# A change to a kernel

A Trainium2 kernel in raw Bass. Each change is traced through the code before it is run; then its result is given, and at the end why.

## The inputs

From the reference program:

~~~python
kernel_name = 'mk_seq_preln_d2_jaxref_r8_bd11f4'
~~~

The reference program's inputs, by name, type and shape:

~~~text
L0_attn_x: float32 [4, 256, 256]
L0_attn_Wqkv: float32 [256, 384]
L0_attn_bqkv: float32 [384]
L0_attn_Wout: float32 [256, 256]
L0_attn_bout: float32 [256]
L0_ffn_gate_w: float32 [32, 256]
L0_ffn_Wg: float32 [32, 256, 96]
L0_ffn_Wu: float32 [32, 256, 96]
L0_ffn_Wd: float32 [32, 96, 256]
L0_ffn_cWg: float32 [16, 256, 128]
L0_ffn_cWu: float32 [16, 256, 128]
L0_ffn_cWd: float32 [16, 128, 256]
L1_attn_w_in: float32 [256, 256]
L1_attn_b_in: float32 [256]
L1_attn_fm_in_w: float32 [1024, 256]
L1_attn_fm_conv_w: float32 [512, 4]
L1_attn_fm_conv_b: float32 [512]
L1_attn_fm_xproj_w: float32 [160, 512]
L1_attn_fm_dt_w: float32 [512, 128]
L1_attn_fm_dt_b: float32 [512]
L1_attn_fm_A_log: float32 [512, 16]
L1_attn_fm_D: float32 [512]
L1_attn_fm_out_w: float32 [256, 512]
L1_attn_bm_in_w: float32 [1024, 256]
L1_attn_bm_conv_w: float32 [512, 4]
L1_attn_bm_conv_b: float32 [512]
L1_attn_bm_xproj_w: float32 [160, 512]
L1_attn_bm_dt_w: float32 [512, 128]
L1_attn_bm_dt_b: float32 [512]
L1_attn_bm_A_log: float32 [512, 16]
L1_attn_bm_D: float32 [512]
L1_attn_bm_out_w: float32 [256, 512]
L1_attn_ln_g: float32 [256]
L1_attn_ln_b: float32 [256]
L1_attn_w_out: float32 [256, 256]
L1_attn_b_out: float32 [256]
L1_ffn_lut: float32 [16]
L1_ffn_gate_idx: int32 [688, 256]
L1_ffn_up_idx: int32 [688, 256]
L1_ffn_down_idx: int32 [256, 688]
~~~

## The kernel

This version passes the check below. Parts that the changes do not touch are left out, as marked.

~~~python
from contextlib import ExitStack
import numpy as np
import concourse.bass as bass
from concourse import mybir
ALU = mybir.AluOpType
ACT = mybir.ActivationFunctionType
AX = mybir.AxisListType
F32 = mybir.dt.float32
F32R = mybir.dt.float32r
U32 = mybir.dt.uint32
I32 = mybir.dt.int32
BF16 = mybir.dt.bfloat16
P = 128
D = 256
KC = D // P
NSEQ, SEQ = 4, 256
T = NSEQ * SEQ
NB = T // P
HALF = 512
NH = T // HALF
# ... lines 21 to 26 left out
NEXP, TOPK, INTER = 32, 4, 96
NCH, CINTER = 16, 128
SMALL = 0.05
NPAIR = NEXP // 2
OVER = T * TOPK // P - 1
TILES = NEXP + OVER
BOTH = 2 * (INTER + CINTER)
SHIFT = 2 * INTER
PW = SHIFT + BOTH
PAIR_W = KC * PW + 3 * D
OVER_W = KC * BOTH + 2 * D
PSLOTS, OSLOTS = 12, 16
XROW = D + 2 * NEXP
# ... lines 40 to 45 stand in the diff
PADC = DCONV - 1
SEGC = SEQ + 2 * PADC
SEGS = SEQ + 1
FI = 688
FB = [(m * P, min(P, FI - m * P)) for m in range((FI + P - 1) // P)]
LUT = 16
FM, UP = FB[-1][0], P // 2
BW = UP + FB[-1][1]
LUTW = KC * (2 * FM + BW) + len(FB) * D
LCH = 865
assert LUTK * LCH >= LUTW
START = 5
class Core:
# ... lines 59 to 63 left out
    def counters(self, prefix, names, by):
        found = [self.sem(prefix + n) for n in names.split()]
# ... lines 66 to 79 left out
    def over(self, name, shape, under, dt=F32, skip=0):
        assert skip + np.prod(shape[1:]) * 4 <= self.size[under.name] and self.size[under.name] % 32 == 0
        return self.nc.alloc_sbuf_tensor_at(name, shape, dt, offset=self.at[under.name] + skip)
    def sb_twice(self, ctx, name, shape, over, over_shape):
# ... lines 84 to 86 left out
        return under, self.nc.alloc_sbuf_tensor_at(over, over_shape, F32R, offset=self.nc.sbuf_base - size)
# ... lines 88 to 91 left out
def keep_awake(e, g, bank, times):
    for _ in range(times):
        e.matmul(bank.rearrange("p (a q) -> p a q", q=P), g.ident[:, :],
                 g.ident[:, :].unsqueeze(1).broadcast_to([P, HALF // P, P]), start=True, stop=True)
def constants(c, g):
    nc = c.nc
    s_set, s_const = c.sem("s_set"), c.sem("s_const")
    with nc.Block() as block:
        @block.gpsimd
        def _(e):
            e.memset(g.ident[:, :], 0.0).then_inc(s_set, 1)
# ... lines 103 to 106 left out
            e.affine_select(out=g.ident[:, :], in_=g.ident[:, :], compare_op=ALU.not_equal, fill=1.0,
                            base=0, pattern=[[-1, P]], channel_multiplier=1).then_inc(s_const, 1)
            e.wait_ge(s_const, 3)
def layernorm(c, g, name, src, feat, loads=None, beside=None, xn=None, table=None):
    nc = c.nc
    sem = lambda n: c.sem(f"{name}_{n}")
    s_stat, s_aggr, s_var, s_sd, s_r, s_xn, s_tp, s_ev = map(sem, "stat aggr var sd r xn tp ev".split())
    with ExitStack() as ctx:
        stats = c.sb(ctx, name + "_stats", [P, NB, 6])
        mv = c.sb(ctx, name + "_mv", [P, NB, 2])
        sm = c.sb(ctx, name + "_sm", [P, 5, NB])
        xn = c.sb(ctx, name + "_xn", [P, NB, D]) if xn is None else xn
        ps = c.ps(ctx, name + "_ps", [P, KC, T])
        var, sd, r, q = (sm[:, i, :] for i in range(4))
        with nc.Block() as block:
# ... lines 122 to 126 left out
            def _(e):
# ... lines 128 to 131 left out
                for n in range(NB):
                    e.wait_ge(s_stat, n + 1)
                    e.bn_aggr(mv[:, n, :], stats[:, n, :]).then_inc(s_aggr, 1)
                e.wait_ge(s_aggr, NB)
                e.tensor_scalar(var, mv[:, :, 1], EPS, None, ALU.add).then_inc(s_var, 1)
                e.wait_ge(s_sd, 1)
                e.reciprocal(r, sd).then_inc(s_r, 1)
                e.wait_ge(s_r, 1)
                e.tensor_tensor(q, r, r, ALU.mult).then_inc(s_r, 1)
                e.wait_ge(s_r, 2)
                e.tensor_tensor(q, q, var, ALU.mult).then_inc(s_r, 1)
                e.wait_ge(s_r, 3)
                e.tensor_scalar(q, q, -0.5, 1.5, ALU.mult, ALU.add).then_inc(s_r, 1)
                e.wait_ge(s_r, 4)
                e.tensor_tensor(r, r, q, ALU.mult).then_inc(s_r, 1)
                e.wait_ge(s_r, 5)
                for n in range(NB):
                    e.tensor_scalar(xn[:, n, :], src[:, n, :], mv[:, n, 0:1], r[:, n:n + 1],
                                    ALU.subtract, ALU.mult).then_inc(s_xn, 1)
                e.wait_ge(s_tp, NB * KC)
                e.tensor_copy(feat[:, 1, :], ps[:, 1, :]).then_inc(s_ev, 1)
            @block.scalar
            def _(e):
                e.wait_ge(s_var, 1)
                e.activation(sd, var, ACT.Sqrt).then_inc(s_sd, 1)
                if table:
                    e.preload_act_table_set(table)
                e.wait_ge(s_tp, NB)
                e.activation(feat[:, 0, :], ps[:, 0, :], ACT.Copy).then_inc(s_ev, 1)
            @block.tensor
            def _(e):
                for k in range(KC):
                    for n in range(NB):
                        e.wait_ge(s_xn, n + 1)
                        e.transpose(ps[:, k, n * P:(n + 1) * P], xn[:, n, k * P:(k + 1) * P],
                                    g.ident[:, :]).then_inc(s_tp, 1)
def attention(c, g, wt, beside):
    nc = c.nc
    sem = c.sem
    s_k, s_q, s_v, s_kh, s_kl, s_qh, s_ql, s_z, s_se, s_ma, s_pk, s_ea, s_ed, s_xb = map(
        sem, [f"at_{n}" for n in "k q v kh kl qh ql z se ma pk ea ed xb".split()])
# ... lines 173 to 176 left out
    s_ex, s_oe, s_pa = c.counters("at_", "ex oe pa", nc.scalar)
# ... lines 178 to 180 left out
    with ExitStack() as ctx:
        qs = c.sb(ctx, "qs", [P, PAIRS, HJ, T], F32R)
        kk = c.sb(ctx, "kk", [P, PAIRS, 2, T], F32R)
        v = c.sb(ctx, "v", [P, NB, KV])
        qh, ql = (c.sb(ctx, n, [P, KC, T], F32R) for n in ("qh", "ql"))
        kh, kl = (c.sb(ctx, n, [KV, T], F32R) for n in ("kh", "kl"))
        vT = c.sb(ctx, "vT", [P, T])
        selq = c.sb(ctx, "selq", [P, 2, KC * PAIRS, P], F32R)
        selk = c.sb(ctx, "selk", [KV, 2, PAIRS, P], F32R)
        only = c.sb(ctx, "only", [P, 2])
# ... lines 191 to 205 left out
        FIRST = len(pieces) // NH
# ... lines 207 to 211 left out
        bank = [t % 4 if t < FIRST + 8 else 1 for t in range(len(pieces))]
# ... lines 213 to 235 left out
        with nc.Block() as block:
# ... lines 237 to 240 left out
            def _(e):
# ... lines 242 to 256 left out
                e.tensor_tensor(g.x[:, :, :], g.x[:, :, :],
                                wt.bout[:, :].unsqueeze(1).broadcast_to([P, NB, D]), ALU.add).then_inc(s_xb, 1)
# ... lines 259 to 282 left out
                def step(b, i):
# ... lines 284 to 291 left out
            def _(e):
# ... lines 293 to 329 left out
                def scores(n, u, s):
# ... lines 331 to 333 left out
                    e.wait_ge(s_ex, START + n - 1)
# ... lines 335 to 371 left out
                def step(b, i):
# ... lines 373 to 388 left out
                all_steps(e, step)
            @block.vector
            def _(e):
                def unpack(t):
                    what, at = pieces[t][0], BANKS[bank[t]]
# ... lines 394 to 408 left out
                e.scalar_tensor_tensor(kl[:, :], kps, wt.bkv[0:KV, 0:1], kh[:, :].bitcast(F32), ALU.add,
                                       ALU.subtract).then_inc(s_kl, 1)
                for i in range(KC):
                    e.wait_ge(s_qh, i + 1)
                    e.scalar_tensor_tensor(ql[:, i, :], qps[i], wt.bq[:, i:i + 1], qh[:, i, :].bitcast(F32), ALU.add,
                                           ALU.subtract).then_inc(s_ql, 1)
# ... lines 415 to 420 left out
                def inverse(n, u, s):
                    e.wait_ge(s_ex, START + n + 1)
                    e.reciprocal(ri[:, u, :], rs[:, u, :]).then_inc(s_ri, 1)
                def copy_out(n, u, s):
                    e.wait_ge(s_pt, START + n + 1)
                    e.wait_ge(s_pv, START + n - 1)
                    kbs = slice(0, QB - u % 2)
                    e.tensor_copy(pT[:, u % 2, kbs, :, :], tps[:, kbs, :, :]).then_inc(s_pe, 1)
                def residual(q, qb):
                    e.wait_ge(s_op, START + q + 1)
                    xs = g.x[:, bass.ds(q, 1), :].rearrange("p a d -> p (a d)")
                    e.tensor_tensor(xs, mps[:, 0:D], xs, ALU.add).then_inc(s_x, 1)
                    e.wait_ge(s_x, START + q + 1)
                    e.bn_stats(g.stats[:, bass.ds(q, 1), :].rearrange("p a d -> p (a d)"), xs).then_inc(s_bn, 1)
                def step(b, i):
# ... lines 436 to 445 left out
                all_steps(e, step)
            @block.scalar
            def _(e):
                def unpack(t):
                    what, at = pieces[t][0], BANKS[bank[t]]
# ... lines 451 to 453 left out
                    if what == "k":
                        _, p, h = pieces[t]
                        for a in range(2):
                            i = e.activation(kk[:, p, a, half(h)], at, ACT.Copy, scale=only[:, a:a + 1])
                        i.then_inc(s_ea, 1)
                    elif what == "v":
                        e.activation(v[:, :, :], at.rearrange("p (n w) -> p n w", n=NB), ACT.Copy).then_inc(s_ea, 1)
                    else:
                        _, p, h, j = pieces[t]
                        e.activation(qs[:, p, j, half(h)], at, ACT.Copy).then_inc(s_ea, 1)
# ... lines 464 to 474 left out
                def second_copy(n, u, s):
                    if u % 2:
                        e.wait_ge(s_pt, START + n + 1)
                        e.wait_ge(s_pv, START + n - 1)
                        e.activation(pT[:, u % 2, 1, :, :], tps[:, 1, :, :], ACT.Copy).then_inc(s_pa, 1)
                def exps(n, u, s):
# ... lines 481 to 486 left out
                    a.then_inc(s_ex, 1)
                def heads_out(q, qb):
                    e.wait_ge(s_pv, START + (q + 1) * HJ)
                    e.wait_ge(s_op, START + q - 1)
                    e.activation(oT[:, qb, :, :].rearrange("p k t -> p (k t)"), ops[:, 0:HP * P],
                                 ACT.Copy).then_inc(s_oe, 1)
                def step(b, i):
# ... lines 494 to 497 left out
                    if at := unit(b, i, SCORES):
                        exps(*at)
                    if at := block_end(b, i, VALUES):
                        heads_out(*at)
                all_steps(e, step)
HIGH = 3.0e38
ROWS_SKIP, W_SKIP = 68160, 8192
# ... lines 505 to 513 stand in the diff
    s_xs = sem("xs_out")
    s_wp2 = [sem(f"ex_wp{i}") for i in range(PSLOTS)]
    s_wo2 = [sem(f"ex_wo{i}") for i in range(OSLOTS)]
    XG = 6
    s_xg = [sem(f"ex_xg{i}") for i in range(XG)]
    s_sc = g.scattered
    s_pl = sem("sl_pl")
    s_z, lut_in, s_lf = sem("ex_z"), sem("ex_lut_in"), sem("ex_lf")
    s_tx, s_xc, s_gu, s_si, s_wm, s_ws, s_a, s_ta, s_ac, s_d, s_yc = map(
        sem, [f"ex_{n}" for n in "tx xc gu si wm ws a ta ac d yc".split()])
    s_eqt, s_leq, s_ad = sem("sl_eqt"), sem("lut_eq"), sem("lut_ad")
    wring = c.sb(ctx, "wring", [P, PSLOTS * PAIR_W])
    lt = c.sb(ctx, "lt", [P, 2, LCH + 3])
    eq = c.sb(ctx, "eq", [P, 4, LCH + 3], BF16)
    lut_i = c.over("lut_i", [P, LUTW], wring, I32, skip=4 * (PSLOTS - 8) * PAIR_W)
    lut_n = c.sb(ctx, "lut_n", [P, LUTK * LCH + 3], BF16)
    xnw = c.sb(ctx, "xnw", [P, NB, XROW])
    mv, sm = c.sb(ctx, "ln2_mv", [P, NB, 2]), c.sb(ctx, "ln2_sm", [P, 4, NB])
    var, sd, r, q = (sm[:, i, :] for i in range(4))
    taken = (PSLOTS - 5) * PAIR_W * 4
    def temporary(name, shape, dt=F32):
        nonlocal taken
        made = c.over(name, shape, wring, dt, skip=taken)
        taken += 4 * int(np.prod(shape[1:]))
        return made
    lg, rest = (temporary(n, [P, NB, NEXP + TOPK]) for n in ("lg", "rest"))
# ... lines 540 to 546 stand in the diff
    at_tile = c.sb(ctx, "at_tile", [P, NB, TOPK, TILES + 1])
    tile_of = temporary("tile_of", [P, NB, TOPK, TILES + 1], F32R)
    plane = temporary("plane", [P, TOPK, TILES + 1])
    far, tsum, spare = (temporary(n, [P, TILES + 1]) for n in ("far", "tsum", "spare"))
    apart = c.over("apart", [P, TOPK, P], lt, skip=4 * T)
    cnt = temporary("cnt", [P, NEXP, 7])
    nfl, ovb, dd = (temporary(n, [P, NEXP]) for n in ("nfl", "ovb", "dd"))
    ones, iop = (c.sb(ctx, n, [P, P]) for n in ("ones", "iop"))
    tri2, ones2 = (c.sb(ctx, n, [P, P], BF16) for n in ("tri2", "ones2"))
    mask2 = c.sb(ctx, "mask2", [P, NB, NEXP], BF16)
    iot, ioe, ioo = c.sb(ctx, "iot", [P, TILES + 1]), c.sb(ctx, "ioe", [P, NEXP]), c.sb(ctx, "ioo", [P, OVER])
    ioh = c.sb(ctx, "ioh", [P, 7])
    e1, e2 = c.sb(ctx, "e1c", [P, NEXP]), c.sb(ctx, "e2c", [P, NEXP])
# ... lines 560 to 563 left out
    cmp = c.over("cmp", [P, OVER, NEXP], lt)
    li, ri = (c.sb(ctx, n, [P, TILES + 1], I32) for n in ("li", "yi"))
    iod = c.sb(ctx, "iod", [P, TOPK + TILES + 1])
    gw, mean, off = c.sb(ctx, "gw", [P, KC, D]), c.sb(ctx, "mean", [P, P]), c.sb(ctx, "off", [P, KC, P])
    xg = c.sb(ctx, "xg", [P, XG, XROW])
    xT = c.sb(ctx, "xT", [P, 2, D])
    si = c.sb(ctx, "si", [P, 2, INTER + CINTER])
    wm, ws = c.sb(ctx, "wm", [P, 2, 2, NEXP]), c.sb(ctx, "wsc", [P, 2, 2])
    a = c.over("a", [P, 2, 2, P], g.feat)
# ... lines 573 to 581 stand in the diff
    rows = [P, TOPK, NB // NH, D]
    g.rows_at, g.w_at = c.at[wring.name] + ROWS_SKIP, c.at[wring.name] + W_SKIP
    g.rows0 = c.over("rows_sum0", rows, wring, skip=ROWS_SKIP)
    g.wh = c.over("wh_in", [P, KC, 2 * DI], wring, F32R, skip=W_SKIP)
    g.wl = c.over("wl_in", [P, KC, 2 * DI], wring, F32R, skip=W_SKIP + 8 * KC * DI)
    win = c.over("win_raw", [P, KC, 2 * DI], wring, skip=4 * 4 * PAIR_W)
    def over_at(i):
# ... lines 589 to 617 left out
    def load_rows(e, parts):
        for i in range(TILES - YB, TILES):
            e.wait_ge(s_sc[i % YB], 16 * (i // YB + 1))
        for j in parts:
            e.dma_start(g.rows0[:, j, :, :], dram["ys"][j * ROWS:j * ROWS + HALF, :]
                        .rearrange("(n p) d -> p n d", p=P)).then_inc(g.rows_in[j], 16)
    with nc.Block() as block:
# ... lines 625 to 649 left out
            load_rows(e, range(TOPK // 2))
        @block.scalar
        def _(e):
            e.wait_ge(s_var, 1)
            e.activation(sd, var, ACT.Sqrt).then_inc(s_sd, 1)
            e.preload_act_table_set("exp_and_others")
            for b in range(NB // 2):
# ... lines 657 to 665 stand in the diff
            for k in range(KC):
                e.activation(off[:, k, :], mean[:, :], ACT.Identity, scale=wt.ln[:, 1, k:k + 1]).then_inc(s_of, 1)
            e.wait_ge(s_sh, 1)
# ... lines 669 to 675 stand in the diff
                for n in some:
                    e.wait_ge(s_eqt, n + 1)
                    e.activation(tile_of[:, n, :, :], at_tile[:, n, :, :], ACT.Identity,
                                 scale=tokm[:, n:n + 1]).then_inc(s_bv, 1)
            for i, n in enumerate(range(NB - BY_ACT, NB)):
                if i:
                    by_token(range(NB // 2 - 1))
# ... lines 683 to 690 left out
            for k in range(LUTK):
                w = min((k + 1) * LCH, LUTW)
                e.activation(lut_n[:, k * LCH:w], lut_i[:, k * LCH:w], ACT.Copy).then_inc(s_lf, 1)
            def copy_x(t):
# ... lines 695 to 697 left out
                e.activation(xT[:, t % 2, :], xps[:, t % 2, 0:D], ACT.Copy).then_inc(s_xc, 1)
            def silu(t):
# ... lines 700 to 702 left out
                if second(t):
                    e.activation(si[:, t % 2, INTER:], gups[:, t % 2, 0:CINTER], ACT.Silu)
                    e.activation(si[:, t % 2, 0:INTER], gups[:, t % 2, BOTH - INTER:BOTH], ACT.Silu).then_inc(s_si, 1)
                else:
                    e.activation(si[:, t % 2, :], gups[:, t % 2, INTER:SHIFT + CINTER], ACT.Silu).then_inc(s_si, 1)
            def copy_a(t):
# ... lines 709 to 711 left out
                e.activation(aT[:, t % 2, :, :].rearrange("p k t -> p (k t)"), aps[:, t % 2, 0:2 * P],
                             ACT.Copy).then_inc(s_ac, 1)
            def copy_y(t):
# ... lines 715 to 717 left out
                e.activation(y[:, t % YB, :], yps[:, t % 2, 0:D], ACT.Copy).then_inc(s_yc, 1)
# ... lines 719 to 731 left out
        def _(e):
            for n in range(NB):
                e.bn_aggr(mv[:, n, :], g.stats[:, n, :]).then_inc(s_aggr, 1)
            e.wait_ge(s_aggr, NB)
            e.tensor_scalar(var, mv[:, :, 1], EPS, None, ALU.add).then_inc(s_var, 1)
            e.wait_ge(s_sd, 1)
            e.reciprocal(r, sd).then_inc(s_r, 1)
            e.wait_ge(s_r, 1)
            e.tensor_tensor(q, r, r, ALU.mult).then_inc(s_r, 1)
            e.wait_ge(s_r, 2)
            e.tensor_tensor(q, q, var, ALU.mult).then_inc(s_r, 1)
            e.wait_ge(s_r, 3)
            e.tensor_scalar(q, q, -0.5, 1.5, ALU.mult, ALU.add).then_inc(s_r, 1)
# ... lines 745 to 761 stand in the diff
            for n in range(NB):
                e.match_replace(rest[:, n, :], m8[:, n, :], lg[:, n, :], -HIGH).then_inc(s_mr, 1)
            e.wait_ge(s_mr, NB)
            e.tensor_scalar(mask2[:, :, :], rest[:, :, 0:NEXP], -HIGH, None, ALU.is_equal).then_inc(s_mk, 1)
            e.wait_ge(s_ex, 1)
            e.scalar_tensor_tensor(me[:, :, :], rest[:, :, 0:NEXP], -HIGH, xp[:, :, :], ALU.is_equal,
# ... lines 768 to 787 stand in the diff
            e.tensor_tensor_scan(ovend[:, :], ones[:, 0:NEXP], nfl[:, :], 0.0, ALU.mult, ALU.add).then_inc(s_sl, 1)
            e.wait_ge(s_sl, 3)
            e.tensor_tensor(ovb[:, :], ovend[:, :], nfl[:, :], ALU.subtract).then_inc(s_sl, 1)
            e.wait_ge(s_sl, 4)
            e.scalar_tensor_tensor(dd[:, :], ovb[:, :], float(P), e2[:, :], ALU.mult, ALU.add).then_inc(s_sl, 1)
            e.wait_ge(s_sl, 5)
            e.scalar_tensor_tensor(t1[:, :, :], rps[:, 0:NB, :], float(P), dd[:, :].unsqueeze(1)
                                   .broadcast_to([P, NB, NEXP]), ALU.is_ge, ALU.mult).then_inc(s_sl, 1)
            e.wait_ge(s_sl, 6)
            e.tensor_tensor(t1[:, :, :], rps[:, 0:NB, :], t1[:, :, :], ALU.add).then_inc(s_sl, 1)
            e.wait_ge(s_sl, 7)
            e.tensor_tensor(t2[:, :, :], t1[:, :, :], mask2[:, :, :], ALU.mult).then_inc(s_sl, 1)
            e.wait_ge(s_sl, 8)
            e.wait_ge(s_cc, 1)
            e.tensor_tensor(key[:, :, :], t2[:, :, :], e1m[:, :, :], ALU.add).then_inc(s_sl, 1)
            e.wait_ge(s_sl, 9)
            for n in range(NB):
                e.max(v8[:, n, :], key[:, n, :]).then_inc(s_sl, 1)
            e.wait_ge(s_sl, 17)
            e.tensor_scalar(slot[:, :, :], v8[:, :, 0:TOPK], 1.0, None, ALU.subtract).then_inc(s_sl, 1)
            e.wait_ge(s_sl, 18)
            e.tensor_scalar(slot[:, :, :], slot[:, :, :], P - 1, None, ALU.bitwise_and).then_inc(s_sl, 1)
            e.wait_ge(s_sl, 19)
            e.tensor_copy(lane[:, :, :], slot[:, :, :]).then_inc(s_sl, 1)
            e.wait_ge(s_sl, 20)
            e.scalar_tensor_tensor(tl[:, :, :], v8[:, :, 0:TOPK], 1.0, lane[:, :, :], ALU.subtract,
                                   ALU.subtract).then_inc(s_sl, 1)
            e.tensor_scalar(lneg[:, :, :], lane[:, :, :], -1.0, None, ALU.mult).then_inc(s_va, 1)
            e.wait_ge(s_sl, 21)
            for n in range(NB):
                if n < NB - BY_ACT:
                    e.tensor_tensor(place_of[:, n, :, :], iop[:, :].unsqueeze(1).broadcast_to([P, TOPK, P]),
                                    lane[:, n, :].unsqueeze(2).broadcast_to([P, TOPK, P]), ALU.is_equal).then_inc(s_av, 1)
                wide = [P, TOPK, TILES + 1]
                e.tensor_tensor(at_tile[:, n, :, :], iot[:, :].unsqueeze(1).broadcast_to(wide),
                                tl[:, n, :].unsqueeze(2).broadcast_to(wide), ALU.is_equal).then_inc(s_eqt, 1)
# ... lines 824 to 829 left out
            e.scalar_tensor_tensor(li[:, :], tsum[:, :], float(T), far[:, :], ALU.add, ALU.add).then_inc(s_li, 1)
            e.wait_ge(s_pl, 1)
            e.tensor_tensor(plane[:, :, :], plane[:, :, :], iod[:, 0:TOPK].unsqueeze(2).broadcast_to([P, TOPK, TILES + 1]),
# ... lines 833 to 841 left out
            e.wait_ge(s_wp, 1)
            e.tensor_tensor(wt.w_out[:, :, :], gw[:, :, :], wps[:, 0:1, :].broadcast_to([P, KC, D]),
                            ALU.subtract).then_inc(s_wo, 1)
            e.scalar_tensor_tensor(wt.b_out[:, :], wps[:, 1, :], float(D), wt.b_out[:, :], ALU.mult,
                                   ALU.add).then_inc(s_wo, 1)
            e.tensor_tensor(cmp[:, :, :], ovend[:, :].unsqueeze(1).broadcast_to([P, OVER, NEXP]),
                            ioo[:, :].unsqueeze(2).broadcast_to([P, OVER, NEXP]), ALU.is_le).then_inc(s_ox, 1)
# ... lines 849 to 854 left out
            e.tensor_tensor(own[:, :, :], ioe[:, :].unsqueeze(1).broadcast_to([P, OVER, NEXP]),
                            ovx[:, :].unsqueeze(2).broadcast_to([P, OVER, NEXP]), ALU.is_equal).then_inc(s_eq, 1)
            def chosen(t):
# ... lines 858 to 863 left out
                e.tensor_tensor(wm[:, b, :, :], xg[:, t % XG, D:].rearrange("p (a e) -> p a e", a=2),
                                own[:, i, :].unsqueeze(1).broadcast_to([P, 2, NEXP]), ALU.mult).then_inc(s_wm, 1)
                e.wait_ge(s_wm, i + 1)
                e.tensor_reduce(ws[:, b, :], wm[:, b, :, :], AX.X, ALU.add).then_inc(s_ws, 1)
            def hidden(t):
# ... lines 869 to 881 left out
                e.scalar_tensor_tensor(a[:, b, 0, 0:INTER], gups[:, b, ul:ul + INTER], w1, si[:, b, 0:INTER],
                                       ALU.mult, ALU.mult)
                e.scalar_tensor_tensor(a[:, b, 1, :], gups[:, b, us:us + CINTER], w2, si[:, b, INTER:],
# ... lines 885 to 923 left out
            for i, p in enumerate(WPARTS):
                e.wait_ge(g.s_wh, i + 1)
                e.tensor_tensor(g.wl[:, :, p], win[:, :, p], g.wh[:, :, p].bitcast(F32), ALU.subtract).then_inc(g.s_wl, 1)
        @block.gpsimd
        def _(e):
            small = dict(allow_small_or_imprecise_dtypes=True)
            e.memset(lg[:, :, NEXP:], HIGH).then_inc(s_pad, 1)
            e.memset(mean[:, :], 1.0 / D).then_inc(s_1d, 1)
            e.memset(ones[:, :], 1.0).then_inc(s_k1, 1)
            e.wait_ge(s_k1, 1)
            e.tensor_copy(ones2[:, :], ones[:, :]).then_inc(s_k1, 1)
            e.affine_select(out=iop[:, :], in_=ones[:, :], compare_op=ALU.is_gt, fill=0.0, base=0, pattern=[[1, P]],
                            channel_multiplier=-1).then_inc(s_k1, 1)
            e.wait_ge(s_k1, 3)
            e.tensor_copy(tri2[:, :], iop[:, :]).then_inc(s_k1, 1)
            e.wait_ge(s_k1, 4)
            e.iota(e1[:, :], [[P, NEXP]], base=1, channel_multiplier=0, **small).then_inc(s_k1, 1)
            e.iota(e2[:, :], [[-P, NEXP]], base=(NEXP - 1) * P, channel_multiplier=0, **small).then_inc(s_k1, 1)
            e.iota(ioh[:, :], [[P, 7]], base=P, channel_multiplier=0, **small).then_inc(s_k1, 1)
            e.iota(iop[:, :], [[1, P]], base=0, channel_multiplier=0, **small).then_inc(s_k1, 1)
            e.iota(iot[:, :], [[P, TILES + 1]], base=0, channel_multiplier=0, **small).then_inc(s_k1, 1)
            e.iota(tokm[:, :], [[P, NB]], base=-T, channel_multiplier=1, **small).then_inc(s_k1, 1)
            e.iota(iod[:, :], [[0, (TOPK + TILES + 1) // YB], [ROWS, YB]], base=0, channel_multiplier=0, **small).then_inc(s_k1, 1)
            e.iota(lastrow[:, :], [[1, 1]], base=0, channel_multiplier=1, **small).then_inc(s_k1, 1)
# ... lines 948 to 959 stand in the diff
                    e.wait_ge(s_a, t - XG + 1)
                e.indirect_dma_start(xg[:, t % XG, :], None, dram["xs"],
                                     bass.IndirectOffsetOnAxis(ap=li[:, t:t + 1], axis=0)).then_inc(s_xg[t % XG], 16)
            def scatter(t):
                e.wait_ge(s_yc, t + 1)
                if t == 0:
                    e.wait_ge(s_ri, 1)
# ... lines 967 to 971 left out
                if s + XG < TILES:
                    gather(s + XG)
                if 0 <= s - 3:
                    scatter(s - 3)
            e.memset(wm[:, 0, 0, 0:1], 0.0)
        @block.tensor
        def _(e):
# ... lines 979 to 1009 stand in the diff
            e.matmul(rps[:, 1:, :], ones2[:, :], mask2[:, 0, :].unsqueeze(1).broadcast_to([P, NB, NEXP]), start=True,
                     stop=False, skip_group_check=True)
            e.matmul(rps[:, 1:NB, :], tri2[:, :], mask2[:, 1:, :], start=False, stop=False, skip_group_check=True)
            for n in range(1, NB):
# ... lines 1014 to 1022 stand in the diff
                else:
                    e.wait_ge(s_ap, 2 * TOPK * (n - NB + BY_ACT + 1))
                e.wait_ge(s_bv, n + 1)
                for j in range(TOPK):
                    mm = e.matmul(sps[:, j, :], place_of[:, n, j, :], tile_of[:, n, j, :], start=n + j == 0,
                                  stop=n == NB - 1 and j == TOPK - 1, skip_group_check=True)
            mm.then_inc(s_ls, 1)
            keep_awake(e, g, gups[:, 1, :], 4)
            def turn_x(t):
# ... lines 1032 to 1034 left out
                for k in range(KC):
                    mm = e.transpose(xps[:, t % 2, k * P:(k + 1) * P], xg[:, t % XG, k * P:(k + 1) * P], g.ident[:, :])
                mm.then_inc(s_tx, 1)
            def gate_up(t):
# ... lines 1039 to 1044 left out
                for k in range(KC):
                    mm = e.matmul(gups[:, t % 2, 0:BOTH], xT[:, t % 2, k * P:(k + 1) * P], both[k], start=k == 0,
                                  stop=k == KC - 1)
                mm.then_inc(s_gu, 1)
            def turn_a(t):
# ... lines 1050 to 1052 left out
                for k in range(2):
                    mm = e.transpose(aps[:, t % 2, k * P:(k + 1) * P], a[:, t % 2, k, :], g.ident[:, :])
# ... lines 1055 to 1077 left out
NHS = HALF // SEQ
# ... lines 1079 to 1082 left out
BROWS, CROWS = 3, 5
# ... lines 1084 to 1089 left out
LPARTS = [slice(i * LUTW // 8, (i + 1) * LUTW // 8) for i in range(8)]
WPARTS = [slice(i * D, (i + 1) * D) for i in range(2 * DI // D)]
# ... lines 1092 to 1096 left out
class Side:
    def __init__(self, program):
        self.program, self.due = program, -1
    def advance(self, step):
        while self.due <= step:
# ... lines 1102 to 1136 left out
def dt_weights(e, dram, dr, sc):
    e.dma_start(sc.xp[:, :, :], dram[dr + "_xproj_wT"].rearrange("(k p) n -> p k n", p=P)).then_inc(sc.xp_in, 16)
    e.dma_start(sc.dtw[:, :], dram[dr + "_dt_wT"]).then_inc(sc.xp_in, 16)
def mamba(c, g, dram, wt, ws, acc, hh, hl, xn, sc, first_weights):
    nc = c.nc
    sem = lambda n: c.sem("mb_" + n)
    by_seq = lambda ap: ap.rearrange("p (b s) -> p b s", s=SEQ)
    s_ys = g.rows_in + [sem(f"ys{i}") for i in range(TOPK)]
    s_yx = [sem(f"yx{h}") for h in range(NH)]
    s_st, s_ag, s_va, s_sd, s_in1, s_xn, s_tp, s_ft = map(sem, "st ag va sd in1 xn tp ft".split())
    s_in, s_h, s_hh, s_hl, s_wp = map(sem, "in h hh hl wp".split())
    s_wh, s_wl = g.s_wh, g.s_wl
    s_pad, s_A, s_dg, s_res, s_lh, s_ll = map(sem, "pad A dg res lh ll".split())
    s_x, s_raw, s_c, s_cv, s_z, s_zc, s_xi, s_sz = map(sem, "x raw c cv z zc xi sz".split())
    s_tap, s_cs = sem("tap"), sem("cs")
    s_nt = sem("nt")
    s_xb, s_bcc, s_bc, s_xl, s_lr, s_dm, s_ab, s_e1, s_ln, s_mx, s_dt, s_dtc, s_u = map(
        sem, "xb bcc bc xl lr dm ab e1 ln mx dt dtc u".split())
    s_uf, s_s0 = sem("uf"), sem("s0")
    s_rb, s_rc = ([sem(f"row_{n}{i}") for i in range(w)] for n, w in (("b", BROWS), ("c", CROWS)))
    s_dd, s_yt, s_yb = map(sem, "dd yt yb".split())
    s_da, s_ub, s_sc, s_hv, s_hp, s_av, s_ap, s_sk, s_g, s_om, s_oa = map(
        sem, "da ub sc hv hp av ap sk g om oa".split())
    xi, sz, dt, u, raw, e1 = sc.xi, sc.sz, sc.dt, sc.u, sc.raw, sc.e1
    RB, RC, uB, hS, hV, hP = sc.RB, sc.RC, sc.uB, sc.hS, sc.hV, sc.hP
    with ExitStack() as ctx:
        ya = [c.ps(ctx, f"ya{i}", [P, HALF]) for i in range(2)]
# ... lines 1164 to 1172 left out
        HB = NB // NH
        mv, sm = c.sb(ctx, "ln3_mv", [P, NB, 2]), c.sb(ctx, "ln3_sm", [P, 4, NB])
# ... lines 1175 to 1196 left out
        def conv_tensor(e, k, m):
# ... lines 1198 to 1200 left out
            for t in range(PADC):
# ... lines 1202 to 1204 left out
                mm = e.matmul(S1[:, :], sc.dg[:, m, t, :], raw[:, m % 2, :, o:o + SEQ], start=False, stop=t == PADC - 1,
                              skip_group_check=True)
            mm.then_inc(s_c, 1)
        def project_tensor(e, k):
            e.wait_ge(s_wl, len(WPARTS) * (k // 2 + 1))
            e.wait_ge(s_hl, KC * min(k + 1, NH))
# ... lines 1211 to 1291 left out
        def sum_tensor(e, k, d):
            e.wait_ge(s_mx, DB * k + d + 1)
            e.wait_ge(s_ln, DB * k + d + 1)
            e.matmul(DTB[d][:, :], g.ident[:, :], u[:, d, :], start=False, stop=True,
                     skip_group_check=True).then_inc(s_dt, 1)
# ... lines 1297 to 1311 left out
        def last_out_tensor(e):
# ... lines 1313 to 1316 left out
            for m in range(KC):
                for q in range(2):
                    e.matmul(LB[m][:, :], sc.wo[:, q, m * P:(m + 1) * P], sz[:, k % 2, q, :], start=q == 0, stop=False,
                             skip_group_check=True)
# ... lines 1321 to 1399 left out
        def skip(e, pair, b):
# ... lines 1401 to 1408 left out
            if pair == LASTPAIR:
                mm = e.matmul(ya[b][:, :], sc.dgd[:, d, :], xi[:, seg % 2, d, :], start=True, stop=False,
                              skip_group_check=True)
            else:
                for q in range(HALF // P):
                    at = slice(q * P, (q + 1) * P)
                    mm = e.matmul(ya[b][:, at], xi[:, seg % 2, d, at], sc.dgd[:, d, :], start=q == 0, stop=False,
                                  skip_group_check=True)
# ... lines 1417 to 1703 left out
        with nc.Block() as block:
# ... lines 1705 to 1850 left out
            def _(e):
# ... lines 1852 to 1859 left out
                def gate(pair, b):
# ... lines 1861 to 1885 left out
                def normal(h):
                    var, sd, r, q = (sm[:, i, h * HB:(h + 1) * HB] for i in range(4))
# ... lines 1888 to 2053 left out
def finish(c, g, out, wt, acc, lh, ll):
    nc = c.nc
    sem = lambda n: c.sem("fo_" + n)
    s_t, s_z, s_bs, s_ag, s_va, s_ln, s_r, s_nw, s_x, s_xn, s_tp, s_hi, s_lo = map(
        sem, "t z bs ag va ln r nw x xn tp hi lo".split())
    s_g, s_u, s_si, s_a, s_ah, s_al, s_y, s_xo, s_o = map(sem, "g u si a ah al y xo o".split())
    M, HB = len(FB), NB // NH
# ... lines 2061 to 2064 left out
    with ExitStack() as ctx:
        (gh, uh, bh, dh), (gl, ul, bl, dl) = views(lh), views(ll)
        xh, xl = (c.sb(ctx, n, [P, KC, T], F32R) for n in ("ff_xh", "ff_xl"))
        xn = c.sb(ctx, "ff_xn", [P, NB, D])
        st, mv = c.sb(ctx, "fo_st", [P, 2, NB, 6]), c.sb(ctx, "fo_mv", [P, 2, NB, 2])
# ... lines 2070 to 2287 left out
def build(nc, dram, out):
    with ExitStack() as ctx:
# ... lines 2290 to 2292 left out
        g.feat = c.sb(ctx, "feat", [P, KC, T])
        g.lutw = c.sb(ctx, "lutw", [P, LUTK * LCH])
        g.ident = c.sb(ctx, "ident", [P, P])
# ... lines 2296 to 2298 left out
        dram["xs"] = nc.dram_tensor("x_rows", (ROWS, XROW), F32, kind="Internal").ap()
        dram["ys"] = nc.dram_tensor("y_rows", (TOPK * ROWS, D), F32, kind="Internal").ap()
        dram["bc"] = nc.dram_tensor("bc_rows", (2 * DS, T), F32, kind="Internal").ap()
        wt = Shared()
        chunks = lambda name: dram[name].rearrange("(k p) n -> p k n", p=P)
        wt.gate, wt.w_in, wt.w_out = (c.sb(ctx, n, [P, KC, w]) for n, w in
                                      (("gate", NEXP), ("w_in", D), ("w_out", D)))
        wt.b_in, wt.b_out = c.sb(ctx, "b_in", [P, KC]), c.sb(ctx, "b_out", [P, D])
        wt.ln = c.sb(ctx, "ln_gb", [P, 2, KC])
# ... lines 2308 to 2312 left out
        wt.at_in, wt.late_in, wt.zero_in = c.kept("at_in"), c.kept("late_in"), c.kept("zero_in")
        at = ctx.enter_context(ExitStack())
        wt.wq, wt.wkv = (c.sb(at, n, [P, KC, w]) for n, w in (("wq", D), ("wkv", 2 * KV)))
        wt.wout = c.sb(at, "wout", [P, HJ // 2, D])
        wt.bq, wt.bkv, wt.bout = (c.sb(at, n, [P, w]) for n, w in (("bq", KC), ("bkv", 1), ("bout", D)))
# ... lines 2318 to 2352 left out
        with ExitStack() as mm:
# ... lines 2354 to 2392 left out
            xn = c.over("ln3_xn", [P, NB, D], sc.u)
            mamba(c, g, dram, wt, [wf, wb], acc, hh, hl, xn, sc, first_weights)
        finish(c, g, out, wt, acc, lh, ll)
def kernel(**inputs):
# ... lines 2397 to 2406 left out
    lg, lu, sg, su = (by_feature(f["L0_ffn_" + n]) for n in ("Wg", "Wu", "cWg", "cWu"))
    ld, sd = full_rows(f["L0_ffn_Wd"]), f["L0_ffn_cWd"]
# ... lines 2409 to 2416 left out
    gate, up = f["L1_ffn_gate_idx"], f["L1_ffn_up_idx"]
# ... lines 2418 to 2442 left out
    dram = {k[3:]: nc.dram_tensor(k, v.shape, mybir.dt.from_np(v.dtype), kind="ExternalInput").ap()
# ... lines 2444 to 2448 left out
~~~

## The check

Each version is built for the chip and then run in the instruction-level simulator with its race detector on. The run must end, and the outputs must be finite and agree with the reference within bounds. A version can fail by a data race, a semaphore race, a deadlock, NaN or inf, wrong values, a read of memory that it has not written, or a refusal by the build. The simulator fills memory that was never written with NaN and refuses most reads of bytes that still belong to an earlier tile.

## Change 1, to the kernel above

~~~diff
--- before.py
+++ after.py
@@ -40,6 +40,7 @@
 ROWS = T + P
 YB = 4
 LUTK = 5
+BY_POOL = 6
 BY_ACT = 2
 DI, DS, DCONV, DTR = 512, 16, 4, 128
 DB = DI // P
@@ -505,9 +506,9 @@
 WIN_FREE = 50
 def experts(c, g, dram, wt, ctx):
     nc, sem = c.nc, c.sem
-    s_aggr, s_var, s_sd, s_r, s_xn, s_tp, s_ft = map(sem, [f"ln2_{n}" for n in "aggr var sd r xn tp ft".split()])
-    s_lt, s_lT, s_lg, s_pad, s_le, s_m8, s_mr, s_mk, s_sh, s_ex, s_me, s_sm, s_rc, s_cw, s_rk = map(
-        sem, [f"rt_{n}" for n in "lt lT lg pad le m8 mr mk sh ex me sm rc cw rk".split()])
+    s_aggr, s_var, s_sd, s_r, s_xn, s_xp, s_tp, s_ft = map(sem, [f"ln2_{n}" for n in "aggr var sd r xn xp tp ft".split()])
+    s_lg, s_pad, s_le, s_m8, s_mr, s_mk, s_sh, s_ex, s_me, s_sm, s_rc, s_cw, s_rk = map(
+        sem, [f"rt_{n}" for n in "lg pad le m8 mr mk sh ex me sm rc cw rk".split()])
     s_1d, s_gw, s_of, s_wp, s_wo, s_k1, s_cc = map(sem, [f"rt_{n}" for n in "1d gw of wp wo k1 cc".split()])
     s_sl, s_va = sem("sl_steps"), sem("sl_va")
     s_av, s_ap, s_bv, s_ls, s_ts, s_ri, s_li, s_ox, s_oi, s_eq = map(sem, [f"sl_{n}" for n in "av ap bv ls ts ri li ox oi eq".split()])
@@ -540,7 +541,6 @@
     m8, v8 = temporary("m8", [P, NB, 8]), temporary("v8", [P, NB, 8])
     xp, me, t1, t2, e1m, key = (temporary(n, [P, NB, NEXP]) for n in ("xp", "me", "t1", "t2", "e1m", "key"))
     rsm = temporary("rsm", [P, 2, NB])
-    lT = c.over("lgT", [NEXP, T], lt)
     lane, lneg, tl = (temporary(n, [P, NB, TOPK]) for n in ("lane", "lneg", "tl"))
     slot = temporary("slot", [P, NB, TOPK], I32)
     place_of = temporary("place_of", [P, NB, TOPK, P], F32R)
@@ -573,9 +573,9 @@
     aT = c.over("aT", [P, 2, 2, P], g.feat, skip=4 * 512)
     y = c.over("y", [P, YB, D], g.feat, skip=4 * 1024)
     xps, gups, aps, yps = (c.ps(ctx, n, [P, 2, HALF]) for n in ("xps", "gups", "aps", "yps"))
-    ltps = aps[0:NEXP, :, :]
-    lps = xps[:, 0, 0:NB * NEXP].rearrange("p (n e) -> p n e", n=NB)
+    lps = [bank[:, 0, 0:NB // NH * NEXP].rearrange("p (n e) -> p n e", e=NEXP) for bank in (xps, aps)]
     rps = xps[:, 1, 0:(NB + 1) * NEXP].rearrange("p (n e) -> p n e", e=NEXP)
+    xs_rows = dram["xs"][0:T, :].rearrange("(n p) d -> p n d", p=P)
     wps = yps[:, 0, :].rearrange("p (a d) -> p a d", a=2)
     sps = yps[:, 1, 0:TOPK * (TILES + 1)].rearrange("p (j t) -> p j t", j=TOPK)
     turned = [gups[:, 0, :], gups[:, 1, :], yps[:, 0, :], yps[:, 1, :]]
@@ -657,9 +657,10 @@
                 e.wait_ge(s_tp, b + 1)
                 e.activation(g.feat[:, :, 2 * b * P:(2 * b + 2) * P], turned[b].rearrange("p (k t) -> p k t", k=KC),
                              ACT.Copy).then_inc(s_ft, 1)
+            e.wait_ge(s_xn, BY_POOL)
+            e.wait_ge(s_xp, NB - BY_POOL)
+            e.dma_start(xs_rows[:, :, 0:D], xnw[:, :, 0:D]).then_inc(s_xs, 16)
             e.wait_ge(wt.late_in, wt.late_n)
-            e.wait_ge(s_lt, 1)
-            e.activation(lT[:, 0:HALF], ltps[:, 0, :], ACT.Copy).then_inc(s_lT, 1)
             for k in range(KC):
                 e.activation(gw[:, k, :], wt.w_out[:, k, :], ACT.Identity, scale=wt.ln[:, 0, k:k + 1]).then_inc(s_gw, 1)
             e.wait_ge(s_1d, 1)
@@ -669,7 +670,7 @@
             e.activation(xp[:, :, :], xp[:, :, :], ACT.Exp).then_inc(s_ex, 1)
             e.preload_act_table_set("silu_and_others")
             e.wait_ge(s_cw, 2)
-            e.dma_start(dram["xs"][0:T, :].rearrange("(n p) d -> p n d", p=P), xnw[:, :, :]).then_inc(s_xs, 16)
+            e.dma_start(xs_rows[:, :, D:], xnw[:, :, D:]).then_inc(s_xs, 16)
             e.wait_ge(s_k1, 14)
             e.wait_ge(s_va, 1)
             def by_token(some):
@@ -745,17 +746,17 @@
             e.wait_ge(s_r, 4)
             e.tensor_tensor(r, r, q, ALU.mult).then_inc(s_r, 1)
             e.wait_ge(s_r, 5)
-            for n in range(NB):
+            for n in range(BY_POOL):
                 e.tensor_scalar(xnw[:, n, 0:D], g.x[:, n, :], mv[:, n, 0:1], r[:, n:n + 1],
                                 ALU.subtract, ALU.mult).then_inc(s_xn, 1)
-            e.wait_ge(s_lt, 2)
-            e.tensor_copy(lT[:, HALF:], ltps[:, 1, :]).then_inc(s_lT, 1)
-            e.wait_ge(s_lg, 1)
             e.wait_ge(s_pad, 1)
-            e.tensor_copy(lg[:, :, 0:NEXP], lps).then_inc(s_le, 1)
-            e.wait_ge(s_le, 1)
-            for n in range(NB):
-                e.max(m8[:, n, :], lg[:, n, :]).then_inc(s_m8, 1)
+            for h in range(NH):
+                some = slice(h * NB // NH, (h + 1) * NB // NH)
+                e.wait_ge(s_lg, h + 1)
+                e.tensor_copy(lg[:, some, 0:NEXP], lps[h]).then_inc(s_le, 1)
+                e.wait_ge(s_le, h + 1)
+                for n in range(NB)[some]:
+                    e.max(m8[:, n, :], lg[:, n, :]).then_inc(s_m8, 1)
             e.wait_ge(s_m8, NB)
             e.tensor_tensor(xp[:, :, :], lg[:, :, 0:NEXP], m8[:, :, TOPK:TOPK + 1].broadcast_to([P, NB, NEXP]),
                             ALU.subtract).then_inc(s_sh, 1)
@@ -768,20 +769,12 @@
                                    ALU.mult).then_inc(s_me, 1)
             e.wait_ge(s_me, 1)
             e.tensor_reduce(rsm[:, 0, :], me[:, :, :], AX.X, ALU.add).then_inc(s_sm, 1)
-            e.wait_ge(s_sm, 1)
-            e.reciprocal(rsm[:, 1, :], rsm[:, 0, :]).then_inc(s_rc, 1)
-            e.wait_ge(s_rc, 1)
-            e.tensor_tensor(xnw[:, :, D:D + NEXP], me[:, :, :], rsm[:, 1, :].unsqueeze(2)
-                            .broadcast_to([P, NB, NEXP]), ALU.mult).then_inc(s_cw, 1)
-            e.wait_ge(s_cw, 1)
-            e.tensor_scalar(xnw[:, :, D + NEXP:], xnw[:, :, D:D + NEXP], SMALL, None, ALU.mult).then_inc(s_cw, 1)
             e.wait_ge(s_k1, 14)
-            e.wait_ge(s_mk, 1)
-            e.tensor_tensor(e1m[:, :, :], mask2[:, :, :], e1[:, :].unsqueeze(1).broadcast_to([P, NB, NEXP]),
-                            ALU.mult).then_inc(s_cc, 1)
             e.wait_ge(s_rk, 1)
             e.tensor_tensor(cnt[:, :, :], rps[:, NB, :].unsqueeze(2).broadcast_to([P, NEXP, 7]),
                             ioh[:, :].unsqueeze(1).broadcast_to([P, NEXP, 7]), ALU.is_gt).then_inc(s_sl, 1)
+            e.wait_ge(s_sm, 1)
+            e.reciprocal(rsm[:, 1, :], rsm[:, 0, :]).then_inc(s_rc, 1)
             e.wait_ge(s_sl, 1)
             e.tensor_reduce(nfl[:, :], cnt[:, :, :], AX.X, ALU.add).then_inc(s_sl, 1)
             e.wait_ge(s_sl, 2)
@@ -948,12 +941,24 @@
             e.iota(ioo[:, :], [[1, OVER]], base=0, channel_multiplier=0, **small).then_inc(s_k1, 1)
             e.iota(ioe[:, :], [[1, NEXP]], base=0, channel_multiplier=0, **small).then_inc(s_k1, 1)
             e.memset(lut_n[:, LUTW:], 0.0).then_inc(s_z, 1)
-            e.wait_ge(s_ft, NB // 2)
-            e.wait_ge(s_lg, 1)
+            e.wait_ge(s_r, 5)
+            for n in range(BY_POOL, NB):
+                e.tensor_scalar(xnw[:, n, 0:D], g.x[:, n, :], mv[:, n, 0:1], r[:, n:n + 1],
+                                ALU.subtract, ALU.mult).then_inc(s_xp, 1)
+            e.wait_ge(s_lg, NH)
             for b in range(2):
                 e.memset(a[:, b, 0, INTER:], 0.0).then_inc(s_z, 1)
+            e.wait_ge(s_mk, 1)
+            e.wait_ge(s_k1, 14)
+            e.tensor_tensor(e1m[:, :, :], mask2[:, :, :], e1[:, :].unsqueeze(1).broadcast_to([P, NB, NEXP]),
+                            ALU.mult).then_inc(s_cc, 1)
+            e.wait_ge(s_rc, 1)
+            e.tensor_tensor(xnw[:, :, D:D + NEXP], me[:, :, :], rsm[:, 1, :].unsqueeze(2)
+                            .broadcast_to([P, NB, NEXP]), ALU.mult).then_inc(s_cw, 1)
+            e.wait_ge(s_cw, 1)
+            e.tensor_scalar(xnw[:, :, D + NEXP:], xnw[:, :, D:D + NEXP], SMALL, None, ALU.mult).then_inc(s_cw, 1)
             e.wait_ge(s_li, 1)
-            e.wait_ge(s_xs, 16)
+            e.wait_ge(s_xs, 32)
             e.wait_ge(wt.zero_in, wt.zero_n)
             def gather(t):
                 if t >= XG:
@@ -979,31 +984,20 @@
             keep_awake(e, g, aps[:, 1, :], 3)
             for b in range(NB // 2):
                 for n in range(2 * b, 2 * b + 2):
-                    e.wait_ge(s_xn, n + 1)
+                    e.wait_ge(s_xn, n + 1) if n < BY_POOL else e.wait_ge(s_xp, n - BY_POOL + 1)
                     for k in range(KC):
                         o = k * 2 * P + n % 2 * P
                         mm = e.transpose(turned[b][:, o:o + P], xnw[:, n, k * P:(k + 1) * P], g.ident[:, :])
                 mm.then_inc(s_tp, 1)
             e.wait_ge(wt.late_in, wt.late_n)
-            for h in range(NH):
-                e.wait_ge(s_ft, NB // 4 * (h + 1))
+            for n in range(NB):
+                e.wait_ge(s_ft, n // 2 + 1)
                 for k in range(KC):
-                    mm = e.matmul(ltps[:, h, :], wt.gate[:, k, :], g.feat[:, k, h * HALF:(h + 1) * HALF], start=k == 0,
-                                  stop=k == KC - 1)
-                mm.then_inc(s_lt, 1)
-            for n in range(NB):
-                if n % (NB // NH) == 0:
-                    e.wait_ge(s_lT, NH)
-                mm = e.transpose(lps[:, n, :], lT[:, n * P:(n + 1) * P], g.ident[0:NEXP, 0:NEXP])
-            mm.then_inc(s_lg, 1)
-            e.wait_ge(s_gw, KC)
-            e.wait_ge(s_1d, 1)
-            for k in range(KC):
-                e.matmul(wps[:, 0, :], mean[:, :], gw[:, k, :], start=k == 0, stop=k == KC - 1)
-            e.wait_ge(s_of, KC)
-            for k in range(KC):
-                mm = e.matmul(wps[:, 1, :], off[:, k, :], wt.w_out[:, k, :], start=k == 0, stop=k == KC - 1)
-            mm.then_inc(s_wp, 1)
+                    mm = e.matmul(lps[n // (NB // NH)][:, n % (NB // NH), :], g.feat[:, k, n * P:(n + 1) * P], wt.gate[:, k, :], start=k == 0,
+                                  stop=k == KC - 1, skip_group_check=True)
+                if n % (NB // NH) == NB // NH - 1:
+                    mm.then_inc(s_lg, 1)
+            keep_awake(e, g, aps[:, 1, :], 1)
             e.wait_ge(s_k1, 4)
             e.wait_ge(s_mk, 1)
             e.matmul(rps[:, 0, :], tri2[:, :], mask2[:, 0, :], start=True, stop=False, skip_group_check=True)
@@ -1014,9 +1008,17 @@
                 mm = e.matmul(rps[:, n + 1:, :], ones2[:, :], mask2[:, n, :].unsqueeze(1).broadcast_to([P, NB - n, NEXP]),
                               start=False, stop=n == NB - 1, skip_group_check=True)
             mm.then_inc(s_rk, 1)
-            keep_awake(e, g, gups[:, 1, :], 2)
-            e.wait_ge(s_sl, 9)
-            keep_awake(e, g, gups[:, 1, :], 2)
+            e.wait_ge(s_gw, KC)
+            e.wait_ge(s_1d, 1)
+            for k in range(KC):
+                e.matmul(wps[:, 0, :], mean[:, :], gw[:, k, :], start=k == 0, stop=k == KC - 1)
+            e.wait_ge(s_of, KC)
+            for k in range(KC):
+                mm = e.matmul(wps[:, 1, :], off[:, k, :], wt.w_out[:, k, :], start=k == 0, stop=k == KC - 1)
+            mm.then_inc(s_wp, 1)
+            for step in (3, 6, 9, 13):
+                e.wait_ge(s_sl, step)
+                keep_awake(e, g, gups[:, 1, :], 1)
             for n in range(NB):
                 if n < NB - BY_ACT:
                     e.wait_ge(s_av, n + 1)
~~~

### Trace

1. Hunks, in order.
- `BY_POOL = 6` is added.
- `s_xp` is added; `s_lt` and `s_lT` go.
- `lT` (over `lt`) is removed.
- `ltps` goes; `lps` becomes two views, bank 0 of `xps` and bank 0 of `aps`, each [P, 4, 32]; `xs_rows` is a view of `dram["xs"][0:T]`.
- ScalarE: new DMA of `xnw[:, :, 0:D]` on `s_xs`; the `lT` copy and its wait on `s_lt` go.
- ScalarE: the later DMA carries only `xnw[:, :, D:]`.
- VectorE: normalises blocks 0 to 5 only; copies `lps[h]` and runs `max` per half.
- VectorE: `e1m` and the two `s_cw` writes leave; the reciprocal moves below `cnt`.
- GpSimd: normalises blocks 6 and 7, takes `e1m` and the `s_cw` writes, waits `s_lg >= 2` and `s_xs >= 32`, drops `s_ft`.
- TensorE: waits `s_xn` or `s_xp`; logits become direct matmuls into `lps`; one `keep_awake` on `aps[:, 1, :]`.
- TensorE: `wps` matmuls move after `s_rk`; four `keep_awake` calls gated on `s_sl`.

2. Normalisation split. NB = 8, NH = 2, KC = 2. VectorE raises `s_xn` to 6, GpSimd raises `s_xp` to 2. GpSimd reads `g.x`, `mv`, `r`, all SBUF. Is `r` final? `e.wait_ge(s_r, 5)` follows the fifth increment, `e.tensor_tensor(r, r, q, ALU.mult)`; `mv` precedes it through `s_aggr`. Both pointer scalars are fp32. The two GpSimd instructions write different blocks and neither reads the other's output. TensorE waits: n = 0 `s_xn >= 1`, n = 5 `s_xn >= 6`, n = 6 `s_xp >= 1`, n = 7 `s_xp >= 2`. All are reachable, and each semaphore has one source.

3. First `xs` DMA. It waits `s_xn >= 6` and `s_xp >= 2`, covering columns 0:256 of all eight blocks. Concurrent writes to `xnw` touch 256:288 and 288:320 only. The second DMA waits `s_cw >= 2` and writes DRAM columns 256:320, disjoint from the first. Two DMAs now share `s_xs`; the Trainium skill, "DMA: Bandwidth & Descriptors", warns that an intermediate count on a shared semaphore proves nothing. The printed wait is `e.wait_ge(s_xs, 32)`, the full 2 × 16. Is the earlier DMA unordered against the zero fill behind `wt.zero_in`? Those lines are left out; in the printed code the old DMA over the same rows 0:T was not behind that wait either before GpSimd's `wait_ge(wt.zero_in, ...)`, so the diff adds no rows.

4. Logit matmuls. Block n writes `lps[n // 4][:, n % 4, :]`: n = 0 `xps` bank 0 columns 0:32, n = 3 columns 96:128, n = 4 `aps` bank 0 columns 0:32, n = 7 columns 96:128. Stationary `g.feat[:, k, n*P:(n+1)*P]` is [128, 128], moving `wt.gate[:, k, :]` is [128, 32], output [128 tokens, 32]; both F32. Copy b of `g.feat` covers blocks 2b and 2b+1, so `s_ft >= n // 2 + 1` gives 1 for n = 0, 1 and 4 for n = 6, 7. `wt.gate` is behind `wt.late_in`. Does `start=True` of block n+1 spoil block n? By the Trainium skill, "PSUM — Partial Sum Buffer", the first matmul clears the bank's bits, not its data, and matmuls complete in program order. Block n has both k matmuls done before n+1 starts, so its sums stay.

5. Bank conflicts on the logits. `s_lg` rises at n = 3 and n = 7. VectorE reads `xps` bank 0 after `s_lg >= 1` while TensorE writes `aps` bank 0 and ScalarE reads `yps` (`turned[2]`, `turned[3]`): three different banks. VectorE reads `aps` bank 0 after `s_lg >= 2` while `keep_awake` writes `aps[:, 1, :]`, the other bank. `rps` lies in `xps` bank 1 and is written after `s_mk >= 1`, after both copies. Each `max` follows `s_le >= h + 1`, `s_pad >= 1` precedes both halves, and `s_m8` still totals 8. Later writes to `aps` bank 0 by `turn_a` read `a`, which VectorE's `hidden` writes later in its stream than the copy; their waits are left out.

6. Removed waits. GpSimd's memset of `a` (over `g.feat`) lost `s_ft >= 4`. It waits `s_lg >= 2`, raised by the last matmul that reads `g.feat`, itself behind `s_ft >= 4`; this closes both the write and the read hazard. ScalarE lost `s_lt >= 1` before writing `gw`, which is its own `c.sb` tensor and reads `wt.w_out`, `wt.ln` after `wt.late_in`. `lt` loses a user; `apart` and `cmp` gain no new overlap.

7. Work moved to GpSimd. `e1m` reads `mask2` after `s_mk >= 1` and `e1` after `s_k1 >= 14`. Count: memset, copy, select, copy are 4; eight iotas make 12; `ioo`, `ioe` make 14, matching. VectorE reads `e1m` after `s_cc >= 1`. The weight write reads `me` and `rsm[:, 1, :]` after `s_rc >= 1`; the reciprocal follows `s_sm >= 1`, which follows `s_me >= 1`. The second write reads the first after `s_cw >= 1`, a completion wait. All operands are SBUF fp32 or bf16. Are `me` and `rsm`, temporaries over `wring`, now read too late? They are read before `s_cw` reaches 2. ScalarE waits for that before `by_token`, whose `s_bv` gates the `sps` matmuls, `s_ls`, and so `li`. The ring loads that reclaim those bytes are left out; `tile_of` and `tsum` in the same region live later than this read.

8. Cycles. GpSimd order: `s_r` 5, `s_lg` 2, `s_mk`, `s_rc`, `s_li`. `s_xp` is raised before its wait on `s_lg`. `s_k1` reaches 14 before any of these. `s_rc` needs `s_rk`, which needs `s_k1 >= 4` and `s_mk` only. `s_cc` is raised before GpSimd waits on `s_rc`. ScalarE waits `s_cw >= 2` before `by_token`; `s_cw` needs nothing from `s_bv` or `s_ap`. TensorE's `s_gw`, `s_of` come from ScalarE before its `s_sh` wait. `s_sl` values 3, 6, 9, 13 lie on VectorE's chain (maxes run 10 to 17), which needs `s_rk` and `s_cc`, both earlier. Every wait can be met.

9. Moved `wps`. It writes `yps` bank 0, which was `turned[2]`; ScalarE's read finished at `s_ft` = 3, and TensorE passed `s_ft >= 4` at n = 6. `gups[:, 1, :]` (`turned[1]`) is covered by the same wait. VectorE overwrites `wt.w_out` after `s_wp >= 1`, raised on the last matmul reading it. `sps` is `yps` bank 1, apart from VectorE's read of `wps`.

10. Weighing. No printed line gives a certain fault. The riskiest new access is VectorE's read of `lps[0]` during further logit matmuls, closed by `for bank in (xps, aps)` with `e.wait_ge(s_lg, h + 1)`. A possible race remains in omitted lines: ring loads over `me` and `rsm`, or the zero fill of `xs`. The forecast is a pass.

Verdict before the run: it passes the check (chance of passing: 80 in 100).

### Result

The version passed the check.

## Why change 1 passed

A near version failed with a data race:

~~~text
PsumBankConflict: PSUM bank conflict (core 0): DVE READ(xps) and the earlier PE WRITE(xps) both use PSUM bank 0, partitions 0-31, and nothing orders them: the earlier instruction is PE instruction #703 and engine DVE is only synchronized with PE instructions through #695.
Prior Instruction I-4380 :  PE Matmult out=[dt.float32@xps_set+224:[[1024, 128], [1, 32]]] in=[dt.float32@gate_set+32:[[64, 128], [1, 32]], dt.float32@feat_set+1920:[[2048, 128], [1, 128]]] start_tensor_calc=False stop_tensor_calc=True tile_size=(128, 128) tile_position=(0, 0)  update:S[rt_lg]++1
[cut]
~~~

From that version to this one:

~~~diff
--- before.py
+++ after.py
@@ -574,5 +574,5 @@
     y = c.over("y", [P, YB, D], g.feat, skip=4 * 1024)
     xps, gups, aps, yps = (c.ps(ctx, n, [P, 2, HALF]) for n in ("xps", "gups", "aps", "yps"))
-    lps = xps[:, 0, 0:NB * NEXP].rearrange("p (n e) -> p n e", n=NB)
+    lps = [bank[:, 0, 0:NB // NH * NEXP].rearrange("p (n e) -> p n e", e=NEXP) for bank in (xps, aps)]
     rps = xps[:, 1, 0:(NB + 1) * NEXP].rearrange("p (n e) -> p n e", e=NEXP)
     xs_rows = dram["xs"][0:T, :].rearrange("(n p) d -> p n d", p=P)
@@ -754,5 +754,5 @@
                 some = slice(h * NB // NH, (h + 1) * NB // NH)
                 e.wait_ge(s_lg, h + 1)
-                e.tensor_copy(lg[:, some, 0:NEXP], lps[:, some, :]).then_inc(s_le, 1)
+                e.tensor_copy(lg[:, some, 0:NEXP], lps[h]).then_inc(s_le, 1)
                 e.wait_ge(s_le, h + 1)
                 for n in range(NB)[some]:
@@ -994,5 +994,5 @@
                 e.wait_ge(s_ft, n // 2 + 1)
                 for k in range(KC):
-                    mm = e.matmul(lps[:, n, :], g.feat[:, k, n * P:(n + 1) * P], wt.gate[:, k, :], start=k == 0,
+                    mm = e.matmul(lps[n // (NB // NH)][:, n % (NB // NH), :], g.feat[:, k, n * P:(n + 1) * P], wt.gate[:, k, :], start=k == 0,
                                   stop=k == KC - 1, skip_group_check=True)
                 if n % (NB // NH) == NB // NH - 1:
~~~

The riskiest place is VectorE's early copy of the logits. After `e.wait_ge(s_lg, h + 1)` with h = 0, TensorE still has blocks 4 to 7 to write. The deciding rule comes from the Trainium skill, "PSUM — Partial Sum Buffer": two engines on one bank and 32-partition quadrant collide even on disjoint columns, so a guard goes by bank, not by address.

The near version kept all eight blocks in `xps[:, 0, 0:NB * NEXP]`. Its message names I-4380, which writes `xps_set+224` (7 × 32, block 7) from `feat_set+1920` (1024 + 7 × 128, so k = 1). That is PE instruction #703, while DVE was synchronized only through #695. The gap of 8 equals four blocks times two matmuls, so the DVE read is likely the h = 0 copy, ordered only behind block 3. The message and the skill page agree.

The passing version builds `lps` with `for bank in (xps, aps)`. Blocks 0 to 3 go to `xps[:, 0]`, complete at `s_lg` = 1. Blocks 4 to 7 go to `aps[:, 0]`, read after `s_lg` = 2. The next printed TensorE writes go to `aps[:, 1, :]` and to `rps` in `xps[:, 1]`, both other banks. A chip run: not run.

The trace in hindsight. The forecast was right. Step 5 decided it, and step 10 named the access that the near version's message reports and the `lps` line that the repair changed. The counts hold on recount: `s_k1` reaches 4 + 8 + 2 = 14, the `max` calls take `s_sl` from 9 to 17, and `s_xs` totals 32.

Three steps rested on left-out lines. Step 3 closed the zero fill of `xs` by comparison with the old DMA. Step 5 left out the waits of `turn_a` on `aps` bank 0. Step 7 left out the ring loads over `me` and `rsm`. The simulator found no race in any of them; on the chip, not run.

To carry over. When a change lets VectorE or ScalarE read part of a matmul result while TensorE is still producing the rest, check that the part being read and the part being written lie in different PSUM banks or quadrants; disjoint columns of one bank and a per-half semaphore are not enough.
